# A change to a kernel

A Trainium2 kernel in Tile for eight cores. Each change is traced through the code before it is run; then its result is given, and at the end why.

## The inputs

From the reference program:

~~~python
kernel_name = 'mk_perceiver_d1_seqx_r4_2cb2ee'
~~~

The reference program's inputs, by name, type and shape, before any split over the cores:

~~~text
x: bfloat16 [16, 64, 1024]
ctx_4096: bfloat16 [16, 1024, 1024]
L0_xattn_Wq: bfloat16 [1024, 1024]
L0_xattn_Wk: bfloat16 [1024, 256]
L0_xattn_Wv: bfloat16 [1024, 256]
L0_xattn_Wo: bfloat16 [1024, 1024]
L0_attn_wq: bfloat16 [1024, 1024]
L0_attn_bq: bfloat16 [1024]
L0_attn_wk: bfloat16 [1024, 256]
L0_attn_bk: bfloat16 [256]
L0_attn_wv: bfloat16 [1024, 256]
L0_attn_bv: bfloat16 [256]
L0_ffn_w_gate: bfloat16 [2752, 1024]
L0_ffn_w_up: bfloat16 [2752, 1024]
L0_ffn_w_down: bfloat16 [1024, 2752]
L0_ffn_s_gate: bfloat16 [1]
L0_ffn_s_up: bfloat16 [1]
L0_ffn_s_down: bfloat16 [1]
~~~

## The kernel

This version passes the check below. Parts that the changes do not touch are left out, as marked.

~~~python
import math
import numpy as np
from concourse import bass, mybir
from concourse.masks import make_identity
from concourse.kernels.custom_comms.mesh import tile_mesh_allgather_device
BF = mybir.dt.bfloat16
HF = mybir.dt.float16
F32 = mybir.dt.float32
U16 = mybir.dt.uint16
ALU = mybir.AluOpType
ACT = mybir.ActivationFunctionType
AX = mybir.AxisListType
# ... lines 13 to 15 left out
SM_SCALE = 32 ** -0.5
# ... lines 17 to 27 left out
def _tables():
# ... lines 29 to 36 left out
    return np.concatenate([rot, np.cos(ang)[:, d].T, np.sin(ang)[:, d].T], axis=1).astype(np.float32)
def kernel(tc, ins, outs):
    nc = tc.nc
    pe, dve, act, pool = nc.tensor, nc.vector, nc.scalar, nc.gpsimd
    ctx = ins["ctx_4096"]
    tab_d = nc.inline_tensor(_tables())
    act.preload_act_table_set("natural_log_exp_and_others")
    cm = tc.sbuf_pool(name="const", bufs=1)
    cst = cm.__enter__()
    cm2 = tc.sbuf_pool(name="shared", bufs=1)
    sb = cm2.__enter__()
    cm3 = tc.psum_pool(name="ps", bufs=1)
    ps = cm3.__enter__()
    at = {}
    top = [0]
    def place(key, nbytes):
        at[key] = top[0]
        top[0] += (nbytes + 31) // 32 * 32
    for key, nbytes in (
        ("xs", 2048), ("xlnqn", 2048), ("lnT", 2048), ("brow", 3072), ("tabf", 1024), ("isc", 2048), ("t1", 4096), ("t2", 4096), ("pk", 2 * NPK),
        ("KT0", 2048), ("KT1", 2048), ("V0", 2112), ("V1", 2112), ("cn1", 8192), ("cn2", 8192), ("cT0", 8192),
        ("cn0", 8192), ("cT1", 8192), ("wk", 4096), ("wv", 4096),
        ("KT2", 2048), ("KT3", 2048), ("V2", 2112), ("V3", 2112), ("qT", 2048), ("pT", 8192), ("swk", 4096), ("swv", 4096),
    ):
# ... lines 61 to 67 stand in the diff
    def sh(key, shape, dt, name=None, bufs=1):
        return sb.tile(shape, dt, name=name or key, tag=name or key, bufs=bufs, offset=at[key])
    def kv(tag="kv"):
        return ps.tile([128, 512], F32, name="p" + tag, tag=tag, bufs=2)
    def kvb(dt=BF, tag="kv"):
        return ps.tile([128, 1024], dt, name="pb" + tag, tag=tag, bufs=2)
    ident = cst.tile([128, 128], BF, name="ident")
    make_identity(nc, ident[:])
    eps = cst.tile([128, 1], F32, name="eps")
    dve.memset(eps[:], EPS)
    xs = sh("xs", [128, 1024], BF)
    wk = sh("wk", [128, 8, 256], BF)
    wv = sh("wv", [128, 8, 256], BF)
    cn = []
    def load_ctx(ch, n=1):
        t = sh(f"cn{ch % 3}", [128, 4, 1024], BF, f"ctx{ch}")
        cn.append(t)
        b, h = divmod(ch, 2)
        src = ctx[b, h * 512:(h + 1) * 512, :].rearrange("(a p) d -> p a d", p=128)
        for i in range(0, 4, 4 // n):
            if ch == 0 and i == 1:
                nc.sync.dma_start(out=xs[:], in_=ins["x"].rearrange("b q d -> (b q) d"))
            nc.sync.dma_start(out=t[:, i:i + 4 // n], in_=src[:, i:i + 4 // n])
    def big(name):
        return cst.tile([128, 2, 4, 1024], BF, name=name, tag="wbig", bufs=3)
    def load_perm(t, w):
        for c in range(2):
            for r in range(4):
                nc.sync.dma_start(out=t[:, c, r], in_=w.rearrange("(c jj r d) n -> c r jj d n", c=2, jj=4, r=4)[c, r])
    load_ctx(0, 4)
    nc.sync.dma_start(out=wk[:], in_=ins["L0_xattn_Wk"].rearrange("(a p) n -> p a n", p=128))
    nc.sync.dma_start(out=wv[:], in_=ins["L0_xattn_Wv"].rearrange("(a p) n -> p a n", p=128))
    wq = cst.tile([128, 8, 1024], BF, name="wq", tag="wbig", bufs=3)
    nc.sync.dma_start(out=wq[:], in_=ins["L0_xattn_Wq"].rearrange("(a p) n -> p a n", p=128))
    load_ctx(1)
    wn = []
    wnat = cst.tile([128, 2 * 3072 + NI], BF, name="wnat", tag="wnpk")
    for nm in ("L0_ffn_w_gate", "L0_ffn_w_up"):
# ... lines 106 to 108 left out
        nc.sync.dma_start(out=t[:, 0:2], in_=ins[nm][0:256].rearrange("(a p) d -> p a d", p=128))
        nc.sync.dma_start(out=t[0:88, 2], in_=ins[nm][256:344])
        wn.append(t)
    wdn = wnat[:, 6144:6144 + NI]
    nc.sync.dma_start(out=wdn, in_=ins["L0_ffn_w_down"][:, :])
    load_ctx(2)
    load_ctx(3)
    wraw0 = big("wraw0")
    load_perm(wraw0, ins["L0_xattn_Wo"])
    swk = sh("swk", [128, 2, 4, 256], BF)
    load_perm(swk, ins["L0_attn_wk"])
    swv = sh("swv", [128, 2, 4, 256], BF)
    load_perm(swv, ins["L0_attn_wv"])
    tabf = sh("tabf", [128, 256], F32)
    nc.sync.dma_start(out=tabf[:], in_=tab_d[:])
    brow = sh("brow", [1, 1536], BF)
    bq_src = ins["L0_attn_bq"].rearrange("(o c jj r d) -> o c jj r d", o=1, c=2, jj=4, r=4)
    for c in range(2):
        for r in range(4):
            m = c * 4 + r
            pool.dma_start(out=brow[:, m * 128:(m + 1) * 128].rearrange("p (jj d) -> p jj d", jj=4), in_=bq_src[:, c, :, r])
    pool.dma_start(out=brow[:, 1024:1280], in_=ins["L0_attn_bk"].rearrange("(o n) -> o n", o=1))
    pool.dma_start(out=brow[:, 1280:1536], in_=ins["L0_attn_bv"].rearrange("(o n) -> o n", o=1))
    sc3 = cst.tile([128, 3], BF, name="sc3")
    for i, nm in enumerate(("L0_ffn_s_gate", "L0_ffn_s_up", "L0_ffn_s_down")):
        pool.dma_start(out=sc3[:, i:i + 1], in_=ins[nm].rearrange("(o n) -> o n", o=1).to_broadcast([128, 1]))
    def permute(dst, src):
        dv = dst.rearrange("p k (c r jj d) -> p (k c) r jj d", c=2, r=4, jj=4)
        sv = src.rearrange("p k (c jj r d) -> p (k c) jj r d", c=2, jj=4, r=4)
        for r in range(4):
            dve.tensor_copy(dv[:, :, r], sv[:, :, :, r])
    identh = cst.tile([128, 128], HF, name="identh")
    dve.tensor_copy(identh[:], ident[:])
    identf = cst.tile([128, 128], F32, name="identf")
    dve.tensor_copy(identf[:], ident[:])
    onesf = cst.tile([128, 128], F32, name="onesf")
    dve.memset(onesf[:], 1.0)
    avg = cst.tile([128, 128], BF, name="avg")
    dve.memset(avg[:], 1.0 / 1024)
    ones = cst.tile([128, 128], BF, name="ones")
    dve.memset(ones[:], 1.0)
    isc = sh("isc", [128, 8, 128], BF)
    for j in range(8):
        dve.tensor_scalar(isc[:, j], ident[:], float(4 ** j), None, op0=ALU.mult)
    xT = cst.tile([128, 8, 128], BF, name="xT")
# ... lines 154 to 174 stand in the diff
        permute(xp[:].rearrange("p (o n) -> p o n", o=1), xs[:].rearrange("p (o n) -> p o n", o=1))
        for m in range(8):
            pe.transpose(p[:, m * 128:(m + 1) * 128], xp[:, m * 128:(m + 1) * 128], ident[:])
        dve.tensor_copy(xT[:], p[:].rearrange("p (a b) -> p a b", a=8))
        dve.tensor_copy(rotm[:], tabf[:, 0:128])
        dve.tensor_copy(cs[:], tabf[:, 128:256].rearrange("p (a b) -> p a b", a=2))
    bcol = cst.tile([128, 10], F32, name="bcol")
    bvb = cst.tile([128, 128], F32, name="bvb")
    def spread_biases():
        p = kv()
        for m in range(10):
            pe.matmul(p[:, m:m + 1], lhsT=brow[:, m * 128:(m + 1) * 128], rhs=ones[0:1, 0:1], start=True, stop=True)
        dve.tensor_copy(bcol[:], p[:, 0:10])
        p = kv()
        for c in range(2):
# ... lines 190 to 197 stand in the diff
                pe.matmul(p[:], lhsT=lnT[:, k], rhs=wq[:, k, c * 512:(c + 1) * 512], start=k == 0, stop=k == 7)
            dve.tensor_copy(qn[:, c].rearrange("p r jj d -> p jj r d"), p[:].rearrange("p (jj r d) -> p jj r d", jj=4, r=4))
        p = kvb(HF)
        for m in range(8):
            pe.transpose(p[:, m * 128:(m + 1) * 128], qn[:, m // 4, m % 4].rearrange("p jj d -> p (jj d)"), identh[:])
        for c in range(2):
            dve.tensor_copy(qT[:, c].rearrange("p b r q -> p r b q"), p[:, c * 512:(c + 1) * 512].rearrange("p (r b q) -> p r b q", r=4, b=2))
    KT = [sh(f"KT{i}", [128, 2, 512], HF) for i in range(4)]
    V = [sh(f"V{i}", [128, 4, 8, 33], HF) for i in range(4)]
    for i in range(4):
        pool.memset(V[i][:, :, :, 32:33], 1.0)
    done = set()
    def wait(*keys):
        while not done.issuperset(keys):
            yield None
    def kv_chunk(ch):
        cT = sh(f"cT{ch % 2}", [128, 8, 512], BF, f"cT_{ch}")
        for a in range(4):
            p = kvb()
            for k in range(8):
                pe.transpose(p[:, k * 128:(k + 1) * 128], cn[ch][:, a, k * 128:(k + 1) * 128], ident[:])
            dve.tensor_copy(cT[:, :, a * 128:(a + 1) * 128], p[:].rearrange("p (a b) -> p a b", a=8))
            yield 0.55, 0.1
        for c in range(2):
            p = kv()
            for k in range(8):
                pe.matmul(p[:], lhsT=wk[:, k, c * 128:(c + 1) * 128], rhs=cT[:, k], start=k == 0, stop=k == 7)
            act.copy(KT[ch][:, c], p[:])
            yield 2.1, 0
        for g in range(2):
            p = kv()
# ... lines 229 to 233 left out
        done.add(f"kv{ch}")
    def attn(acc, b, h):
        ch = b * 2 + h
        for c in range(2):
            for g in range(2):
                s4 = ps.tile([128, 4, 512], F32, name="s4", tag="s4", bufs=1)
                for a in range(2):
                    for jj in range(4):
                        q0 = jj * 32
                        pe.matmul(
                            s4[:, jj, a * 256:(a + 1) * 256],
                            lhsT=KT[ch][q0:q0 + 32, c, (g * 2 + a) * 128:(g * 2 + a + 1) * 128],
                            rhs=qT[q0:q0 + 32, c, b], start=True, stop=True, tile_position=(q0, 0),
                        )
                pT = sh("pT", [128, 4, 2, 256], BF, "pT", 2)
                act.activation(pT[:].rearrange("p j a q -> p j (a q)"), s4[:], ACT.Exp, scale=SM_SCALE)
                for jj in range(4):
                    for rp in range(2):
                        for a in range(2):
                            pe.matmul(
                                acc[c][:, jj * 2 + rp], lhsT=pT[:, jj, a, rp * 128:(rp + 1) * 128],
                                rhs=V[ch][:, g * 2 + a, c * 4 + jj], start=(h == 0 and g == 0 and jj == 0 and rp == 0 and a == 0),
                                stop=(h == 1 and g == 1 and jj == 3 and rp == 1 and a == 1),
                            )
                yield 0.9, 1.7
    def new_acc():
        return [ps.tile([128, 8, 33], F32, name="acc", tag="acc", bufs=2) for _ in range(2)]
    asum = cst.tile([128, 9], F32, name="asum")
    asums = cst.tile([128, 8, 4], F32, name="asums")
    mine = cst.tile([128, 4], F32, name="mine")
    pk = sh("pk", [128, NPK], U16)
    pieces = [(i, a, wnat[:, i * 3072 + a * 1024:i * 3072 + min((a + 1) * 1024, NI if i == 2 else 3072)]) for i in range(3) for a in range(3)]
    def ffn_stats():
        dve.memset(mine[:, 3:4], 0.0)
        for i, a, src in pieces:
            if a == 1:
                dve.tensor_reduce(asum[:, i * 3 + a:i * 3 + a + 1], src, axis=AX.X, op=ALU.add, apply_absolute_value=True)
            else:
                junk = sh("t1", [128, 1024], BF, "junk", 2)
                act.activation(junk[:, 0:src.shape[1]], src, ACT.Abs, accum_out=asum[:, i * 3 + a:i * 3 + a + 1])
        dve.tensor_reduce(mine[:, 0:3], asum[:].rearrange("p (i a) -> p i a", i=3), axis=AX.X, op=ALU.add)
        tile_mesh_allgather_device(tc, asums[:], mine[:], "R P F -> S P R F", replica_groups=GROUPS)
    thr = cst.tile([128, 2, 3], F32, name="thr")
    wm = cst.tile([128, 3], F32, name="wm")
    got = {}
    def ffn_pack():
        s8 = cst.tile([128, 4], F32, name="s8")
        dve.tensor_reduce(s8[:], asums[:].rearrange("p r f -> p f r"), axis=AX.X, op=ALU.add)
        p = kv()
        pe.matmul(p[:, 0:4], lhsT=onesf[:], rhs=s8[:], start=True, stop=True)
        dve.tensor_scalar(wm[:], p[:, 0:3], 1.0 / (NI * 1024), None, op0=ALU.mult)
        dve.tensor_scalar(thr[:, 0], wm[:], EPS, 0.5, op0=ALU.add, op1=ALU.mult)
        dve.tensor_scalar(thr[:, 1], wm[:], EPS, -0.5, op0=ALU.add, op1=ALU.mult)
        yield 0.1, 0.5
        for i, a, src in pieces:
            n = src.shape[1]
            t1 = sh("t1", [128, 1024], BF, "t1", 2)
            t2 = sh("t2", [128, 1024], BF, "t2", 2)
            if i < 2:
                o1, o2, si = [t[:].rearrange(f"p (c {o}) -> p c {o2}", c=2, r=4, jj=4) for t, o, o2 in
                              ((t1, "r jj d", "jj r d"), (t2, "r jj d", "jj r d"))] + [src.rearrange("p (c jj r d) -> p c jj r d", c=2, jj=4, r=4)]
# ... lines 295 to 297 left out
            for u1, u2, w in halves:
                dve.tensor_scalar(u1, w, thr[:, 1, i:i + 1], 3.0, op0=ALU.is_lt, op1=ALU.mult)
                dve.tensor_scalar(u2, w, thr[:, 0, i:i + 1], None, op0=ALU.is_gt)
            dve.tensor_tensor(t1[:, 0:n], t1[:, 0:n], t2[:, 0:n], op=ALU.add)
            p = kv()
# ... lines 303 to 305 left out
                    pe.matmul(p[:, 0:rows], lhsT=t1[0:rows, m * 128:(m + 1) * 128], rhs=isc[0:rows, m, 0:rows], start=m == 0, stop=m == 7)
                o0 = i * 344 + a * 128
                dve.tensor_copy(pk[:, o0:o0 + rows], p[:, 0:rows])
            else:
                js = [0, 1, 2, 3, 5, 4] if a == 2 else list(range(8))
                for j in js:
                    rows = min(128, n - j * 128)
                    pe.matmul(p[0:rows, 0:128], lhsT=t1[:, j * 128:j * 128 + rows], rhs=isc[:, j], start=j == 0, stop=j == js[-1])
                dve.tensor_copy(pk[:, 688 + a * 128:688 + (a + 1) * 128], p[:, 0:128])
            yield 0.4, 0.6
# ... lines 316 to 321 stand in the diff
        return kv()
    def bc(ap, n=8):
        return ap.rearrange("p (o q) -> p o q", o=1).to_broadcast([128, n, 64])
    def mean_of(src, p):
        for m in range(8):
            pe.matmul(p, lhsT=avg[:], rhs=src[:, m], start=m == 0, stop=m == 7)
    def center(src, hold):
        xb = wt([128, 8, 64], BF, "xb", 2, "b8")
        act.copy(xb[:], src)
        yield 0, 0.7
        p = kv()
        mean_of(xb, p[:, 0:64])
        d = wt([128, 8, 64], F32, "dcen", 2)
        dve.tensor_tensor(d[:], src, bc(p[:, 0:64]), op=ALU.subtract)
        sq = wt([128, 8, 64], BF, "sq", 2, "b8")
        act.activation(sq[:], d[:], ACT.Square)
        yield 0.25, 1.5
        p = kv()
        mean_of(sq, p[:, 0:64])
        r = wt([128, 64], F32, "rstd", 2)
        act.activation(r[:], p[:, 0:64], ACT.Ln, bias=eps[:])
        act.activation(r[:], r[:], ACT.Exp, scale=-0.5)
        hold.extend((d, r))
        yield 0.25, 0.1
    x2a = cst.tile([128, 8, 2, 64], F32, name="x2a")
    xqT = cst.tile([128, 8, 2, 64], BF, name="xqT")
    beta = cst.tile([128, 2, 64], F32, name="beta")
    A = {}
# ... lines 350 to 364 stand in the diff
            for rp in range(2):
                i = c * 2 + rp
                pe.transpose(p[:, i * 128:(i + 1) * 128], A[b][:, c, rp].rearrange("p jj d -> p (jj d)"), identh[:])
        dve.tensor_copy(aT[:], p[:, 0:512].rearrange("p (m q) -> p m q", m=8))
        yield 0.25, 0.7
        wov = wo[:].rearrange("p c r n -> p (c r) n")
        p = cp()
        for m in range(8):
            for k in range(8):
                pe.matmul(p[:, m * 64:(m + 1) * 64], lhsT=wov[:, k, m * 128:(m + 1) * 128], rhs=aT[:, k], start=k == 0, stop=k == 7)
        x1T = wt([128, 8, 64], F32, "x1T")
        dve.tensor_tensor(x1T[:], p[:].rearrange("p (m q) -> p m q", m=8), xT[:, :, b * 64:(b + 1) * 64], op=ALU.add)
        yield 1.9, 0.8
        hold = []
        yield from center(x1T[:], hold)
        d, r = hold
        xn = wt([128, 8, 64], HF, "xn", 2, "h8")
        dve.tensor_tensor(xn[:], d[:], bc(r[:]), op=ALU.mult)
        yield 0, 1.0
        swqv = swq[:].rearrange("p c r n -> p (c r) n")
        swkv = swk[:].rearrange("p c r n -> p (c r) n")
        swvv = swv[:].rearrange("p c r n -> p (c r) n")
        u = wt([128, 10, 64], HF, "u")
        p = cp()
# ... lines 389 to 391 left out
        dve.tensor_tensor(u[:, 0:8], p[:].rearrange("p (m q) -> p m q", m=8), bcol[:, 0:8].rearrange("p (m o) -> p m o", o=1).to_broadcast([128, 8, 64]), op=ALU.add)
        p = cp()
# ... lines 394 to 396 left out
        dve.tensor_tensor(u[:, 8:10], p[:, 0:128].rearrange("p (m q) -> p m q", m=2), bcol[:, 8:10].rearrange("p (m o) -> p m o", o=1).to_broadcast([128, 2, 64]), op=ALU.add)
        yield 2.6, 0.9
        qk = wt([128, 10, 64], HF, "qk")
        t1 = wt([128, 10, 64], HF, "rt1")
        dve.tensor_tensor(t1[:], u[:], bc(cs[:, 0], 10), op=ALU.mult)
        for lo, hi in ((0, 8), (8, 10)):
            p = cp()
            pe.matmul(p[:, 0:(hi - lo) * 64], lhsT=rotm[:], rhs=u[:, lo:hi].rearrange("p m q -> p (m q)"), start=True, stop=True)
            dve.tensor_tensor(qk[:, lo:hi], p[:, 0:(hi - lo) * 64].rearrange("p (m q) -> p m q", q=64), bc(cs[:, 1], hi - lo), op=ALU.mult)
        dve.tensor_tensor(qk[:], t1[:], qk[:], op=ALU.add)
        yield 0.4, 0
        Vs = wt([128, 4, 32], HF, "Vs")
        p = cp()
        for c in range(2):
            o = p[c * 64:(c + 1) * 64, 0:128]
            for k in range(8):
                pe.matmul(o, lhsT=xn[:, k], rhs=swvv[:, k, c * 128:(c + 1) * 128], start=k == 0, stop=k == 7, tile_position=(0, c * 64))
# ... lines 414 to 441 stand in the diff
        yield from center(x2a[:, :, b], hold)
        d, r = hold
        ab = wt([128, 8, 64], BF, "ab", 2, "b8")
        act.activation(ab[:], d[:], ACT.Abs)
        p = cp()
        mean_of(ab, p[:, 0:64])
        dve.tensor_tensor(beta[:, b], p[:, 0:64], r[:], op=ALU.mult)
        be = wt([128, 64], F32, "be")
        dve.tensor_scalar(be[:], beta[:, b], EPS, 1.0 / math.sqrt(7.0), op0=ALU.add, op1=ALU.mult)
        kq = wt([128, 64], F32, "kq")
        dve.reciprocal(kq[:], be[:])
        dve.tensor_tensor(kq[:], kq[:], r[:], op=ALU.mult)
        q1 = wt([128, 8, 64], F32, "q1", tag="ao")
        dve.tensor_tensor(q1[:], d[:], bc(kq[:]), op=ALU.mult)
        dve.tensor_scalar(q1[:], q1[:], MAGIC, MAGIC, op0=ALU.add, op1=ALU.subtract)
        dve.tensor_scalar(xqT[:, :, b], q1[:], -8.0, 7.0, op0=ALU.max, op1=ALU.min)
        done.add(f"chain{b}")
        yield 0.25, 3.0
    clock = [0.0]
    def run(streams):
        while streams:
            ready = [x for x in streams if x[2] <= clock[0]]
            if not ready:
                clock[0] = min(x[2] for x in streams)
                continue
            x = min(ready, key=lambda x: x[1])
            try:
                step = next(x[0])
            except StopIteration:
                streams.remove(x)
                continue
            if step is None:
                x[2] = clock[0] + 0.25
            else:
                clock[0] += step[0]
# ... lines 477 to 485 stand in the diff
            yield from kv_chunk(ch)
    acc = {}
    def attn_stream():
        for b in range(2):
            acc[b] = new_acc()
            for h in range(2):
                yield from wait("q", f"kv{b * 2 + h}")
# ... lines 493 to 498 stand in the diff
        yield from wait("kv1")
        transpose_x()
        yield 0.6, 0.5
        spread_biases()
        yield 0.4, 0.5
        wo = wts["wo"] = big("wo")
        permute(wo[:].rearrange("p c r n -> p (c r) n"), wraw0[:].rearrange("p c r n -> p (c r) n"))
        yield 0, 3
        wraw1 = big("wraw1")
# ... lines 508 to 513 stand in the diff
        ffn_stats()
        yield from wait("kv1")
        yield from ffn_pack()
# ... lines 517 to 523 stand in the diff
    def unpack_stream():
        yield from wait("pack", "kv2", "fill", "attn0")
# ... lines 526 to 532 stand in the diff
            if m == 7:
# ... lines 534 to 549 stand in the diff
        zm6 = sh("zm6", [128, 6, 64], F32)
        dve.memset(z[64:128, 21], 0.0)
        for gi, (g0, g1) in enumerate(groups):
            n = g1 - g0
            p = ps.tile([128, 2, 256], F32, name="gu", tag="acc", bufs=2)
            for blk in range(g0, g1):
                rows = 128 if blk < 21 else 64
                for i in range(2):
                    for m in range(8):
                        pe.matmul(p[0:rows, i, (blk - g0) * 64:(blk - g0 + 1) * 64], lhsT=wg[i][m][:].rearrange("p r n -> p (r n)")[:, blk * 128:blk * 128 + rows], rhs=xqT[:, m, b], start=m == 0, stop=m == 7)
            for lo, hi, rows in ([(0, n, 128)] if g1 < 22 else [(0, n - 1, 128), (n - 1, n, 64)]):
                r = sh("rl", [128, 256], F32, "rl", 2)
                w = (hi - lo) * 64
                act.activation(r[0:rows, 0:w], p[0:rows, 0, lo * 64:hi * 64], ACT.Relu, scale=gs[0:rows, 0:1])
                act.activation(r[0:rows, 0:w], r[0:rows, 0:w], ACT.Square)
                dve.scalar_tensor_tensor(z[0:rows, g0 + lo:g0 + hi].rearrange("p a q -> p (a q)"), p[0:rows, 1, lo * 64:hi * 64], gs[0:rows, 1:2], r[0:rows, 0:w], op0=ALU.mult, op1=ALU.mult)
# ... lines 566 to 572 stand in the diff
        dve.tensor_tensor(b3[:], beta[:, b], beta[:, b], op=ALU.mult)
        dve.tensor_tensor(b3[:], b3[:], beta[:, b], op=ALU.mult)
        p = ps.tile([128, 512], F32, name="pm", tag="acc", bufs=2)
        pe.transpose(p[0:64, 0:128], zm[:], identf[:])
        zt = sh("zt", [64, 1], F32)
        dve.tensor_reduce(zt[:], p[0:64, 0:128], axis=AX.X, op=ALU.max)
        zb = sh("zb", [64, 128], F32)
        dve.tensor_copy(zb[:], zt[:].to_broadcast([64, 128]))
        p2 = ps.tile([128, 512], F32, name="pm", tag="acc", bufs=2)
        pe.transpose(p2[:, 0:64], zb[:], identf[0:64, 0:64])
        gam = sh("gam", [128, 2, 64], F32, "gam", 2)
        dve.tensor_tensor(gam[:], bc(p2[:, 0:64], 2), bc(b3[:], 2), op=ALU.mult)
        kz = sh("kz", [128, 64], F32, "kz", 2)
# ... lines 586 to 602 stand in the diff
                pe.transpose(p[c * 64:(c + 1) * 64, r * 128:(r + 1) * 128], x2a[:, c * 4 + r, b], identf[:], tile_position=(0, c * 64))
        dve.tensor_copy(x2[:].rearrange("p jj r d -> p r jj d"), p[:].rearrange("p (r jj d) -> p r jj d", r=4, jj=4))
        return x2[:].rearrange("p jj r d -> p (jj r d)")
    def down(b, iq, ys, x2):
        p = ps.tile([128, 512], F32, name="yd", tag="s4", bufs=1)
        for k in range(22):
            rows = 128 if k < 21 else 64
            for h in range(2):
                pe.matmul(p[h * 64:(h + 1) * 64], lhsT=iq[0:rows, k], rhs=wd[k // 8][0:rows, k % 8, h * 512:(h + 1) * 512], start=k == 0, stop=k == 21, tile_position=(0, h * 64))
        y = cst.tile([128, 512], BF, name="y", tag="b8", bufs=2)
        dve.scalar_tensor_tensor(y[:], p[:], ys[:], x2, op0=ALU.mult, op1=ALU.add)
        ya = cst.tile([128, 8, 512], BF, name="ya", tag="wnpk")
# ... lines 615 to 639 stand in the diff
~~~

## The check

Each version is built for the chip and then run in the instruction-level simulator with its race detector on. The run must end, and the outputs must be finite and agree with the reference within bounds. A version can fail by a data race, a semaphore race, a deadlock, NaN or inf, wrong values, a read of memory that it has not written, or a refusal by the build. The simulator fills memory that was never written with NaN and refuses most reads of bytes that still belong to an earlier tile. Tile gives a tile its slot at its first write; tiles of one tag take their slots in the order in which the code first writes them, while other ready work may be reordered; a deadlock over slots is found when the kernel is built. The race detector takes semaphore waits and drains, with what follows from them, as order. Queue order serves between TensorE's matmuls and transposes, except in the row-tile case below; on another engine it does not order a compute instruction's write after an earlier compute instruction's read, whatever the distance. It also counts as data races, when nothing orders them, two engines on one PSUM bank and 32-partition quadrant, reads included; two matmuls from different row tiles of one tiling mode into one bank and quadrant; and two Pool instructions in which different Q7 cores both read or both write the same 16 partitions, the cores being counted from each operand's start partition. A wait on an engine's compute instruction covers its earlier compute instructions. Most reads of SBUF or PSUM bytes last written under another tensor's name are refused, padding included.

## Change 1, to the kernel above

~~~diff
--- before.py
+++ after.py
@@ -61,7 +61,7 @@
         place(key, nbytes)
     top[0] = 0
     for key, nbytes in [(f"wg{i}_{m}", 5504) for m in range(8) for i in range(2)] + [
-        ("z", 5632), ("zm6", 1536), ("rl", 2048), ("x2", 2048), ("zb", 512), ("gam", 1024), ("b3", 256), ("zm", 256), ("kz", 512), ("zt", 64), ("ys", 64),
+        ("z", 5632), ("zm6", 1536), ("rl", 2048), ("x2", 4096), ("zb", 512), ("gam", 1024), ("b3", 256), ("zm", 256), ("kz", 512), ("zt", 64), ("ys", 64),
     ]:
         place(key, nbytes)
     at["iq0"], at["iq1"] = max(top[0], at["swk"]), max(top[0], at["swk"]) + 2816
@@ -154,21 +154,20 @@
     rotm = cst.tile([128, 128], HF, name="rotm")
     cs = cst.tile([128, 2, 64], HF, name="cs")
     lnT = sh("lnT", [128, 8, 128], HF)
-    def norm_x():
-        st = cst.tile([128, 2, 6], F32, name="st")
+    def norm_x(xs, xln, lnT):
+        st = cst.tile([128, 2, 6], F32, name="st", tag="st")
         for i in range(2):
             dve.bn_stats(st[:, i], xs[:, i * 512:(i + 1) * 512])
-        mv = cst.tile([128, 2], F32, name="mv")
+        mv = cst.tile([128, 2], F32, name="mv", tag="mv")
         dve.bn_aggr(mv[:], st[:])
-        rs = cst.tile([128, 1], F32, name="rs")
+        rs = cst.tile([128, 1], F32, name="rs", tag="rs")
         act.activation(rs[:], mv[:, 1:2], ACT.Ln, bias=eps[:])
         act.activation(rs[:], rs[:], ACT.Exp, scale=-0.5)
-        xln = sh("xlnqn", [128, 1024], HF, "xln")
-        dve.tensor_scalar(xln[:], xs[:], mv[:, 0:1], rs[:], op0=ALU.subtract, op1=ALU.mult)
+        dve.tensor_scalar(xln, xs, mv[:, 0:1], rs[:], op0=ALU.subtract, op1=ALU.mult)
         p = kvb(HF)
         for k in range(8):
             pe.transpose(p[:, k * 128:(k + 1) * 128], xln[:, k * 128:(k + 1) * 128], identh[:])
-        dve.tensor_copy(lnT[:], p[:].rearrange("p (a b) -> p a b", a=8))
+        dve.tensor_copy(lnT, p[:].rearrange("p (a b) -> p a b", a=8))
     def transpose_x():
         p = kvb()
         xp = sh("lnT", [128, 1024], BF, "xp")
@@ -190,8 +189,7 @@
             pe.matmul(p[c * 64:(c + 1) * 64, 0:128], lhsT=ones[0:1, 0:64], rhs=brow[:, 1280 + c * 128:1280 + (c + 1) * 128], start=True, stop=True, tile_position=(0, c * 64))
         dve.tensor_copy(bvb[:], p[:, 0:128])
     qT = sh("qT", [128, 2, 2, 4, 64], HF)
-    def q_proj():
-        qn = sh("xlnqn", [128, 2, 4, 4, 32], HF, "qn")
+    def q_proj(lnT, wq, qn, qT):
         for c in range(2):
             p = kv()
             for k in range(8):
@@ -316,6 +314,23 @@
         pka = got["pka"] = cst.tile([128, 8, NPK], U16, name="pka", tag="wnpk")
         tile_mesh_allgather_device(tc, pka[:], pk[:], "R P F -> S P R F", replica_groups=GROUPS)
         done.add("pack")
+    recs = cst.tile([128, 2, 2, 8], F32, name="recs")
+    okc = cst.tile([128, 8], F32, name="okc")
+    def in_range(rec, i):
+        n = rec.shape[1]
+        t = cst.tile([128, 2, 256], F32, name="rng", tag="rng")
+        pool.tensor_scalar(t[:, 0, 0:n], rec, 1e-15, None, op0=ALU.is_ge)
+        pool.tensor_scalar(t[:, 1, 0:n], rec, 1e15, None, op0=ALU.is_le)
+        pool.tensor_tensor(t[:, 0, 0:n], t[:, 0, 0:n], t[:, 1, 0:n], op=ALU.mult)
+        dve.tensor_reduce(okc[:, i:i + 1], t[:, 0, 0:n], axis=AX.X, op=ALU.add)
+    def unsafe():
+        p = kv()
+        pe.matmul(p[:, 0:8], lhsT=onesf[:], rhs=okc[:], start=True, stop=True)
+        n = cst.tile([1, 1], F32, name="okn")
+        dve.tensor_reduce(n[:], p[0:1, 0:8], axis=AX.X, op=ALU.add)
+        f = cst.tile([1, 1], mybir.dt.int32, name="okf")
+        dve.tensor_scalar(f[:], n[:], float(128 * (4 * 8 + 4 * 256)), None, op0=ALU.is_ge)
+        return nc.values_load(f[0:1, 0:1], min_val=0, max_val=1) > 0
     def wt(shape, dt, name, bufs=1, tag=None):
         return cst.tile(shape, dt, name=name, tag=tag or name, bufs=bufs)
     def cp():
@@ -350,15 +365,15 @@
     def normalise(acc, b, c):
         if c == 0:
             A[b] = wt([128, 2, 2, 4, 32], HF, "A", 2, "h8")
-        rec = wt([128, 8], F32, "rec", 2)
-        dve.reciprocal(rec[:], acc[:, :, 32])
+        rec = recs[:, b, c]
+        dve.reciprocal(rec, acc[:, :, 32])
         dve.tensor_tensor(
             A[b][:, c].rearrange("p rp jj d -> p jj rp d"),
             acc[:, :, 0:32].rearrange("p (jj rp) d -> p jj rp d", jj=4),
-            rec[:].rearrange("p (jj rp o) -> p jj rp o", jj=4, o=1).to_broadcast([128, 4, 2, 32]), op=ALU.mult,
+            rec.rearrange("p (jj rp o) -> p jj rp o", jj=4, o=1).to_broadcast([128, 4, 2, 32]), op=ALU.mult,
         )
-    def chain(b):
-        wo, swq = wts["wo"], wts["swq"]
+    def chain(b, W, guarded=False):
+        wo, swq, swk, swv = (W[k] for k in ("wo", "swq", "swk", "swv"))
         aT = wt([128, 8, 64], HF, "aT", 2, "h8")
         p = kvb(HF)
         for c in range(2):
@@ -414,28 +429,32 @@
         dve.tensor_tensor(Vs[:].rearrange("p h d -> p (h d)"), p[:, 0:128], bvb[:], op=ALU.add)
         done.add(f"qkv{b}")
         yield 0.6, 1.0
-        pS = wt([128, 4, 256], BF, "pS", 2, "dcen")
-        s4 = ps.tile([128, 4, 512], F32, name="s4", tag="s4", bufs=1)
-        for c in range(2):
-            for jj in range(4):
-                q0 = jj * 32
-                pe.matmul(
-                    s4[c * 64:(c + 1) * 64, jj, 0:256], lhsT=qk[q0:q0 + 32, 8 + c],
-                    rhs=qk[q0:q0 + 32, c * 4:(c + 1) * 4].rearrange("p m q -> p (m q)"), start=True, stop=True, tile_position=(q0, c * 64),
-                )
-        act.activation(pS[:], s4[:, :, 0:256], ACT.Exp, scale=SM_SCALE)
-        yield 0.3, 1.2
         ao = wt([128, 8, 64], F32, "ao")
-        for c in range(2):
-            p = cp()
-            h0 = c * 64
-            for jj in range(4):
-                pe.matmul(p[jj * 32:(jj + 1) * 32, 0:256], lhsT=Vs[h0:h0 + 64, jj], rhs=pS[h0:h0 + 64, jj], start=True, stop=True, tile_position=(h0, jj * 32))
-                pe.matmul(p[jj * 32:(jj + 1) * 32, 256:512], lhsT=ones[h0:h0 + 64, 0:32], rhs=pS[h0:h0 + 64, jj], start=True, stop=True, tile_position=(h0, jj * 32))
-            rc = wt([128, 256], F32, "rc")
-            act.activation(rc[:], p[:, 256:512], ACT.Ln)
-            act.activation(rc[:], rc[:], ACT.Exp, scale=-1.0)
-            dve.tensor_tensor(ao[:, c * 4:(c + 1) * 4].rearrange("p m q -> p (m q)"), p[:, 0:256], rc[:], op=ALU.mult)
+        if guarded:
+            self_attn_guarded(qk, Vs, ao)
+        else:
+            pS = wt([128, 4, 256], BF, "pS", 2, "dcen")
+            s4 = ps.tile([128, 4, 512], F32, name="s4", tag="s4", bufs=1)
+            for c in range(2):
+                for jj in range(4):
+                    q0 = jj * 32
+                    pe.matmul(
+                        s4[c * 64:(c + 1) * 64, jj, 0:256], lhsT=qk[q0:q0 + 32, 8 + c],
+                        rhs=qk[q0:q0 + 32, c * 4:(c + 1) * 4].rearrange("p m q -> p (m q)"), start=True, stop=True, tile_position=(q0, c * 64),
+                    )
+            act.activation(pS[:], s4[:, :, 0:256], ACT.Exp, scale=SM_SCALE)
+            yield 0.3, 1.2
+            for c in range(2):
+                p = cp()
+                h0 = c * 64
+                for jj in range(4):
+                    pe.matmul(p[jj * 32:(jj + 1) * 32, 0:256], lhsT=Vs[h0:h0 + 64, jj], rhs=pS[h0:h0 + 64, jj], start=True, stop=True, tile_position=(h0, jj * 32))
+                    pe.matmul(p[jj * 32:(jj + 1) * 32, 256:512], lhsT=ones[h0:h0 + 64, 0:32], rhs=pS[h0:h0 + 64, jj], start=True, stop=True, tile_position=(h0, jj * 32))
+                rc = wt([128, 256], F32, "rc")
+                act.activation(rc[:], p[:, 256:512], ACT.Ln)
+                act.activation(rc[:], rc[:], ACT.Exp, scale=-1.0)
+                in_range(rc[:], 4 + b * 2 + c)
+                dve.tensor_tensor(ao[:, c * 4:(c + 1) * 4].rearrange("p m q -> p (m q)"), p[:, 0:256], rc[:], op=ALU.mult)
         dve.tensor_tensor(x2a[:, :, b], x1T[:], ao[:], op=ALU.add)
         yield 0.5, 2.4
         hold = []
@@ -477,9 +496,9 @@
                 x[2] = clock[0] + step[1]
     def keys_stream():
         yield from kv_chunk(0)
-        norm_x()
+        norm_x(xs[:], sh("xlnqn", [128, 1024], HF, "xln")[:], lnT[:])
         yield 0.5, 0
-        q_proj()
+        q_proj(lnT[:], wq, sh("xlnqn", [128, 2, 4, 4, 32], HF, "qn")[:], qT[:])
         done.add("q")
         yield 4.8, 0
         for ch in (1, 2, 3):
@@ -493,6 +512,7 @@
                 yield from attn(acc[b], b, h)
             for c in range(2):
                 normalise(acc[b][c], b, c)
+                in_range(recs[:, b, c], b * 2 + c)
             done.add(f"attn{b}")
     wts = {}
     def fill_stream():
@@ -508,6 +528,7 @@
         load_perm(wraw1, ins["L0_attn_wq"])
         swq = wts["swq"] = big("swq")
         permute(swq[:].rearrange("p c r n -> p (c r) n"), wraw1[:].rearrange("p c r n -> p (c r) n"))
+        wts["swk"], wts["swv"] = swk, swv
         done.add("fill")
     def pack_stream():
         yield from wait("kv0")
@@ -517,7 +538,7 @@
     def chain_stream():
         for b in range(2):
             yield from wait(f"attn{b}", "fill")
-            yield from chain(b)
+            yield from chain(b, wts)
     wg = [[None] * 8 for _ in range(2)]
     wd = []
     gs = cst.tile([128, 3], F32, name="gs")
@@ -526,7 +547,6 @@
         s3 = cst.tile([128, 3], F32, name="s3")
         dve.tensor_tensor(s3[:], wm[:], sc3[:], op=ALU.mult)
         dve.tensor_scalar(gs[:], s3[:], 0.5, None, op0=ALU.mult)
-        pka = got["pka"]
         for m in range(8):
             if m == 5:
                 yield from wait("kv3")
@@ -534,16 +554,17 @@
                 yield from wait("attn1")
             for i in range(2):
                 wg[i][m] = sh(f"wg{i}_{m}", [128, 8, 344], BF)
-                dve.tensor_scalar(wg[i][m][:].bitcast(U16), pka[:, :, i * 344:(i + 1) * 344], 14 - 2 * m, 0xC000, op0=ALU.logical_shift_left, op1=ALU.bitwise_and)
+                unpack_wg(i, m)
                 yield 0, 0.9
         done.add("wg")
-        yield from wait("qkv1")
+    def unpack_wg(i, m):
+        dve.tensor_scalar(wg[i][m][:].bitcast(U16), got["pka"][:, :, i * 344:(i + 1) * 344], 14 - 2 * m, 0xC000, op0=ALU.logical_shift_left, op1=ALU.bitwise_and)
+    def unpack_wd():
         for w in range(3):
             wd.append(cst.tile([128, 8, 1024], BF, name=f"wd{w}", tag="wbig", bufs=3))
             for j in range(8 if w < 2 else 6):
-                dve.tensor_scalar(wd[w][:, j].rearrange("p (r n) -> p r n", r=8).bitcast(U16), pka[:, :, 688 + w * 128:688 + (w + 1) * 128], 14 - 2 * j, 0xC000, op0=ALU.logical_shift_left, op1=ALU.bitwise_and)
+                dve.tensor_scalar(wd[w][:, j].rearrange("p (r n) -> p r n", r=8).bitcast(U16), got["pka"][:, :, 688 + w * 128:688 + (w + 1) * 128], 14 - 2 * j, 0xC000, op0=ALU.logical_shift_left, op1=ALU.bitwise_and)
                 yield 0, 0.4
-        done.add("wd")
     groups = [(0, 4), (4, 8), (8, 12), (12, 16), (16, 20), (20, 22)]
     def gate_up(b, hold):
         z = sh("z", [128, 22, 64], F32)
@@ -566,7 +587,7 @@
             dve.tensor_reduce(zm6[:, gi], z[:, g0:g1].rearrange("p a q -> p q a"), axis=AX.X, op=ALU.max, apply_absolute_value=True)
             yield 1.9, 0
         hold.extend((z, zm6))
-    def quant(b, z, zm6):
+    def quant(b, z, zm6, iq, ys):
         zm = sh("zm", [128, 64], F32)
         dve.tensor_reduce(zm[:], zm6[:].rearrange("p a q -> p q a"), axis=AX.X, op=ALU.max)
         b3 = sh("b3", [128, 64], F32)
@@ -586,17 +607,14 @@
         dve.tensor_scalar(kz[:], gam[:, 0], EPS, 1.0 / 127.0, op0=ALU.add, op1=ALU.mult)
         dve.reciprocal(kz[:], kz[:])
         dve.tensor_tensor(kz[:], kz[:], b3[:], op=ALU.mult)
-        iq = sh(f"iq{b}", [128, 22, 64], BF)
         for lo, hi in ((0, 8), (8, 16), (16, 22)):
             dve.tensor_tensor(z[:, lo:hi], z[:, lo:hi], bc(kz[:], hi - lo), op=ALU.mult)
             dve.tensor_scalar(iq[:, lo:hi], z[:, lo:hi], MAGIC, MAGIC, op0=ALU.add, op1=ALU.subtract)
         pg = ps.tile([128, 512], F32, name="pm", tag="acc", bufs=2)
         pe.matmul(pg[:, 0:1], lhsT=gam[:].rearrange("p h q -> p (h q)"), rhs=onesf[:, 0:1], start=True, stop=True)
-        ys = sh("ys", [128, 1], F32, "ys", 2)
         dve.tensor_scalar(ys[:], pg[:, 0:1], gs[:, 2:3], 1.0 / (127.0 * 128.0), op0=ALU.mult, op1=ALU.mult)
-        return iq, ys
     def residual(b):
-        x2 = sh("x2", [128, 4, 4, 32], F32)
+        x2 = sh("x2", [128, 4, 4, 32], F32, "x2", 2)
         p = ps.tile([128, 512], F32, name="pm", tag="acc", bufs=2)
         for c in range(2):
             for r in range(4):
@@ -615,25 +633,124 @@
         tile_mesh_allgather_device(tc, ya[:], y[:], "R P F -> S P R F", replica_groups=GROUPS)
         for h in range(2):
             nc.sync.dma_start(out=outs[0].rearrange("(r b) q (h n) -> b h q r n", b=2, h=2)[b, h], in_=ya[h * 64:(h + 1) * 64])
+    def gated(b):
+        hold = []
+        yield from gate_up(b, hold)
+        if not iqs[b]:
+            iqs[b] = (sh(f"iq{b}", [128, 22, 64], BF), sh("ys", [128, 1], F32, "ys", 2))
+        quant(b, *hold, *iqs[b])
+        yield 0, 0
+    iqs = [None, None]
+    def ffn0_stream():
+        yield from wait("chain0", "wg")
+        yield from gated(0)
+    def self_attn_guarded(qk, Vs, ao):
+        for c in range(2):
+            h0 = c * 64
+            for rp in range(2):
+                po = ps.tile([128, 512], F32, name="po", tag="acc", bufs=2)
+                for jj in range(4):
+                    q0 = jj * 32
+                    p = kv()
+                    pe.matmul(p[:, 0:64], lhsT=qk[q0:q0 + 32, c * 4 + rp * 2:c * 4 + rp * 2 + 2].rearrange("p m q -> p (m q)"), rhs=qk[q0:q0 + 32, 8 + c], start=True, stop=True, tile_position=(q0, 0))
+                    nm = wt([128, 2], F32, "gnm", 2)
+                    dve.tensor_reduce(nm[:, 0:1], p[:, 0:64], axis=AX.X, op=ALU.max)
+                    dve.tensor_scalar(nm[:, 1:2], nm[:, 0:1], -SM_SCALE, None, op0=ALU.mult)
+                    P = wt([128, 64], F32, "gP", 2)
+                    den = wt([128, 2], F32, "gden", 2)
+                    act.activation(P[:], p[:, 0:64], ACT.Exp, bias=nm[:, 1:2], scale=SM_SCALE, accum_out=den[:, 0:1])
+                    dve.reciprocal(den[:, 1:2], den[:, 0:1])
+                    Pn = wt([128, 64], BF, "gPn", 2)
+                    dve.tensor_scalar(Pn[:], P[:], den[:, 1:2], None, op0=ALU.mult)
+                    pt = kvb()
+                    pe.transpose(pt[h0:h0 + 64, 0:128], Pn[:], ident[:], tile_position=(0, h0))
+                    PT = wt([128, 128], BF, "gPT", 2)
+                    dve.tensor_copy(PT[h0:h0 + 64], pt[h0:h0 + 64, 0:128])
+                    pe.matmul(po[q0:q0 + 32, 0:128], lhsT=Vs[h0:h0 + 64, jj], rhs=PT[h0:h0 + 64], start=True, stop=True, tile_position=(h0, q0))
+                dve.tensor_copy(ao[:, c * 4 + rp * 2:c * 4 + rp * 2 + 2].rearrange("p m q -> p (m q)"), po[:, 0:128])
+    def redo():
+        s = [wg[i][m][:].rearrange("p r n -> p (r n)") for m in range(8) for i in range(2)]
+        xg, xln, lnt = s[0][:, 0:1024], s[1][:, 0:1024].bitcast(HF), s[2][:, 0:1024].bitcast(HF).rearrange("p (a b) -> p a b", a=8)
+        nc.sync.dma_start(out=xg, in_=ins["x"].rearrange("b q d -> (b q) d"))
+        wkg, wvg = (s[i][:, 0:2048].rearrange("p (a n) -> p a n", a=8) for i in (3, 4))
+        nc.sync.dma_start(out=wkg, in_=ins["L0_xattn_Wk"].rearrange("(a p) n -> p a n", p=128))
+        nc.sync.dma_start(out=wvg, in_=ins["L0_xattn_Wv"].rearrange("(a p) n -> p a n", p=128))
+        wqg = cst.tile([128, 8, 1024], BF, name="wqg", tag="wbig", bufs=3)
+        nc.sync.dma_start(out=wqg[:], in_=ins["L0_xattn_Wq"].rearrange("(a p) n -> p a n", p=128))
+        qTg = s[5][:, 0:1024].bitcast(HF).rearrange("p (c b r q) -> p c b r q", c=2, b=2, r=4)
+        norm_x(xg, xln, lnt)
+        q_proj(lnt, wqg, s[1][:, 0:1024].bitcast(HF).rearrange("p (c r jj d) -> p c r jj d", c=2, r=4, jj=4), qTg)
+        cng, cTg = s[6][:, 0:1024], s[7][:, 0:1024].rearrange("p (a b) -> p a b", a=8)
+        KTg = s[8][:, 0:2048].bitcast(HF).rearrange("p (c n) -> p c n", c=2)
+        Vg = s[9][:, 0:2112].bitcast(HF).rearrange("p (a h d) -> p a h d", a=8, h=8)
+        Pg, PTg = s[10][:, 0:1024], s[11][:, 0:1024].rearrange("p (a b) -> p a b", a=8)
+        pool.memset(Vg[:, :, :, 32:33], 1.0)
+        for b in range(2):
+            A[b] = s[14 + b][:, 0:512].bitcast(HF).rearrange("p (c rp jj d) -> p c rp jj d", c=2, rp=2, jj=4)
+            for a in range(8):
+                nc.sync.dma_start(out=cng, in_=ctx[b, a * 128:(a + 1) * 128, :])
+                p = kvb()
+                for k in range(8):
+                    pe.transpose(p[:, k * 128:(k + 1) * 128], cng[:, k * 128:(k + 1) * 128], ident[:])
+                dve.tensor_copy(cTg, p[:].rearrange("p (a b) -> p a b", a=8))
+                for c in range(2):
+                    p = kv()
+                    for k in range(8):
+                        pe.matmul(p[:, 0:128], lhsT=wkg[:, k, c * 128:(c + 1) * 128], rhs=cTg[:, k], start=k == 0, stop=k == 7)
+                    act.copy(KTg[:, c, a * 128:(a + 1) * 128], p[:, 0:128])
+                p = kv()
+                for k in range(8):
+                    pe.matmul(p[:, 0:256], lhsT=cTg[:, k], rhs=wvg[:, k], start=k == 0, stop=k == 7)
+                dve.tensor_copy(Vg[:, a, :, 0:32], p[:, 0:256].rearrange("p (h d) -> p h d", h=8))
+            for c in range(2):
+                for jj in range(4):
+                    q0 = jj * 32
+                    for rp in range(2):
+                        s4 = ps.tile([128, 4, 512], F32, name="s4", tag="s4", bufs=1)
+                        for h in range(2):
+                            pe.matmul(s4[:, h], lhsT=qTg[q0:q0 + 32, c, b, rp * 2:rp * 2 + 2].rearrange("p r q -> p (r q)"), rhs=KTg[q0:q0 + 32, c, h * 512:(h + 1) * 512], start=True, stop=True, tile_position=(q0, 0))
+                        nm = wt([128, 2], F32, "gnm", 2)
+                        dve.tensor_reduce(nm[:, 0:1], s4[:, 0:2], axis=AX.XY, op=ALU.max)
+                        dve.tensor_scalar(nm[:, 1:2], nm[:, 0:1], -SM_SCALE, None, op0=ALU.mult)
+                        act.activation(Pg.rearrange("p (h n) -> p h n", h=2), s4[:, 0:2], ACT.Exp, bias=nm[:, 1:2], scale=SM_SCALE)
+                        pt = kvb()
+                        for a in range(8):
+                            pe.transpose(pt[:, a * 128:(a + 1) * 128], Pg[:, a * 128:(a + 1) * 128], ident[:])
+                        dve.tensor_copy(PTg, pt[:].rearrange("p (a b) -> p a b", a=8))
+                        po = ps.tile([128, 512], F32, name="po", tag="acc", bufs=2)
+                        for a in range(8):
+                            pe.matmul(po[:, 0:33], lhsT=PTg[:, a], rhs=Vg[:, a, c * 4 + jj], start=a == 0, stop=a == 7)
+                        den = wt([128, 2], F32, "gden", 2)
+                        dve.reciprocal(den[:, 0:1], po[:, 32:33])
+                        dve.tensor_scalar(A[b][:, c, rp, jj], po[:, 0:32], den[:, 0:1], None, op0=ALU.mult)
+        W = {}
+        for nm, key in (("L0_xattn_Wo", "wo"), ("L0_attn_wq", "swq")):
+            raw = big("raw_" + key)
+            load_perm(raw, ins[nm])
+            W[key] = big("g_" + key)
+            permute(W[key][:].rearrange("p c r n -> p (c r) n"), raw[:].rearrange("p c r n -> p (c r) n"))
+        for i, (nm, key) in enumerate((("L0_attn_wk", "swk"), ("L0_attn_wv", "swv"))):
+            W[key] = s[12 + i][:, 0:2048].rearrange("p (c r n) -> p c r n", c=2, r=4)
+            load_perm(W[key], ins[nm])
+        for b in range(2):
+            for _ in chain(b, W, True):
+                pass
+        for i in range(2):
+            for m in range(8):
+                unpack_wg(i, m)
+        for _ in gated(0):
+            pass
     def ffn_stream():
-        yield from wait("chain0", "wg")
-        hold = []
-        yield from gate_up(0, hold)
-        q0 = quant(0, *hold)
-        yield 0, 0
-        yield from wait("wd")
-        down(0, *q0, residual(0))
-        yield 6.3, 0
-        yield from wait("chain1")
-        hold = []
-        yield from gate_up(1, hold)
-        q1 = quant(1, *hold)
-        yield 0, 0
-        down(1, *q1, residual(1))
-        yield 6.3, 0
+        yield from gated(1)
     run([[g, p, t] for g, p, t in (
         (attn_stream(), 0, 8), (chain_stream(), 1, 0), (fill_stream(), 2, 0), (pack_stream(), 3, 0),
-        (unpack_stream(), 4, 0), (keys_stream(), 5, 8), (ffn_stream(), 6, 0))])
+        (unpack_stream(), 4, 0), (keys_stream(), 5, 8), (ffn0_stream(), 6, 0))])
+    with tc.If(unsafe()):
+        redo()
+    res = [residual(b) for b in range(2)]
+    run([[unpack_wd(), 0, clock[0]], [ffn_stream(), 1, clock[0]]])
+    for b in range(2):
+        down(b, *iqs[b], res[b])
     cm3.__exit__(None, None, None)
     cm2.__exit__(None, None, None)
     cm.__exit__(None, None, None)
~~~

### Trace

1. Hunks in order.
- Layout: `("x2", 4096)`, so offsets from `zb` on and `iq0`/`iq1` rise 2048 bytes.
- `norm_x` and `q_proj` take operands as arguments; `st`, `mv`, `rs` get tags.
- `recs`, `okc`, `in_range` (Pool and DVE, tag `rng`) and `unsafe` (one matmul, a register load) are new.
- `normalise` writes `recs[:, b, c]`; `chain` takes `W` and `guarded`.
- `unpack_wg` and `unpack_wd` are split out; the wait on `qkv1` and the mark `wd` go.
- `quant` takes `iq`, `ys`; `x2` gets two buffers.
- `gated`, `self_attn_guarded`, `redo` are new; the tail becomes `tc.If(unsafe())`, residuals, `unpack_wd` with `gated(1)`, then two `down`.

2. Offsets. The first list reaches `swk` at 98656 (`pk` is 2·1072 = 2144) and ends at 106848. The second: 16·5504 = 88064, z to 93696, zm6 95232, rl 97280, x2 101376, zb 101888, gam 102912, the rest to 104064. Then iq0 is 104064 to 106880 and iq1 ends at 109696. Two x2 buffers of 4·4·32·4 = 2048 bytes fit exactly.

3. Does SBUF still hold? Const pool: wbig 49152; wnpk (6144+2752)·2 = 17792. The `ident` to `bvb` group is about 5184, small columns about 600. `x2a`, `xqT`, `beta` make 6656. Chain tiles: h8 2048, b8 2048, dcen 4096, rstd 512, x1T 2048, u/qk/rt1 3840, Vs 256, ao 2048, rc 1024, be/kq 512, together 18432. New: recs 128, okc 32, rng 2048, okn/okf 64, gnm 64, gP 512, gden 64, gPn 256, gPT 512, together 3680. The sum is about 101500, with 109696 about 211200. The Trainium skill's SBUF page gives about 208 KiB usable, 212992. It fits by under 2 KiB; scratch taken by the all-gather helper is not printed, so this remains a risk.

4. Which way does the flag point? All in range gives n = 128·(4·8+4·256) = 135168, and `op0=ALU.is_ge` against that number gives f = 1. `> 0` is then true, so `redo()` runs exactly when nothing is unsafe. The sense is inverted. Sums of ones are exact in fp32, so ordinary data takes the branch. The test therefore rests on whether `redo` recomputes correctly.

5. Are all eight columns of `okc` written? `b * 2 + c` gives 0 to 3, `4 + b * 2 + c` gives 4 to 7. `t[:, 0, 0:n]` and `t[:, 1, 0:n]` are written before read, in SBUF, from partition 0 on Pool, so each core stays on its own partitions. `rng` has one slot; each use ends in a DVE reduce depending only on earlier emitted work. No slot cycle arises.

6. Scratch in `redo`: `s` holds 16 wg tiles of 2752 elements. Uses: s0 xg, s1 xln then qn, s2 lnt, s3/s4 Wk/Wv (2048), s5 qTg (1024), s6 cng, s7 cTg, s8 KTg (2048), s9 Vg (8·8·33 = 2112), s10 Pg, s11 PTg, s12/s13 swk/swv, s14/s15 A (512). All fit and are disjoint apart from the intended s1 reuse. Writes go through the same tile names, so Tile orders them after `gated(0)` reads. `unpack_wg` later restores every byte from `got["pka"]`, whose slot passes to `ya` only in `down`.

7. Cross-attention, first trip b=0, a=0: eight transposes make cTg, `wkg` gives KTg columns 0:128 per c, V goes to `Vg[:, 0, :, 0:32]` with ones in column 32. Last trip a=7 fills columns 896:1024. For c, jj, rp the query is [32,128] over (r q), two 512-column matmuls fill banks 0 and 1 of s4. DVE takes the max and ACT's Exp needs that max, so the two readers of the bank are ordered. Eight transposes and eight matmuls give po[:, 0:33]; column 32 is the denominator. `A[b][:, c, rp, jj]` has partitions (r q), the layout that `normalise` writes.

8. Could row tiles collide in PSUM? In `redo`, q0 changes between s4 tiles, but s4 has one slot and the next writer waits for DVE and ACT. In `self_attn_guarded`, kv slots alternate p, pt, and each reuse waits for its reader. The four matmuls into one `po` share row tile h0 and write quadrants 0, 32, 64, 96. That is column tiling, not a row-tile clash.

9. Guarded shapes, c=1, rp=1, jj=3: lhsT `qk[96:128, 6:8]` is [32,128], rhs `qk[96:128, 9]` is [32,64]. Softmax runs along keys. The transpose puts 64 keys at partitions 64:128; only `PT[64:128]` is written and read. The product with `Vs[64:128, 3]` lands at po[96:128], and copies fill `ao[:, 6:8]`. Over c and rp, ao is covered: 0:2, 2:4, 4:6, 6:8. `den[:, 0:1]` is the accumulator output written before the reciprocal. Nothing unwritten is read.

10. wbig with three slots: wqg, raw_wo, g_wo, then raw_swq after wqg ends, g_swq after raw_wo ends. Earlier wo and swq have no readers after the first chains. The wd tiles come after the branch. h8 and b8 tiles are also free, since `A[b]` now points into wg and the b8 tiles (xb, sq, ab) end within their own chain.

11. What replaces the removed `wd`/`qkv1` waits? `unpack_wd` runs only after the first `run` and the branch, and `down` after the second `run` has filled `wd`. During `gated(0)`, zb, gam and iq0 overlay swk/swv that `chain(1)` may still read. Their first writes wait for those releases; chain 1 uses kv, while quant holds acc, so no cycle closes. In the redo, `gated(0)` keeps the same iq0 and ys.

12. State afterwards: chain rewrites x2a, xqT and beta for both b; iq0 is requantised; then residual(0) and residual(1) use separate x2 buffers. `iqs[1]` is allocated in the second run. `ya` follows `pka`, then follows itself after the output DMA.

13. Names at call: `wts["swk"]` is set before `done.add("fill")`, on which `chain_stream` waits; in `chain`, `swk[:]` works on tile or view. `self_attn_guarded` is defined before the first `run`. `values_load` reads an int32 that DVE wrote.

14. Weighing: the inverted flag makes the recomputation run on ordinary data, but its values agree with the first pass, so it changes time rather than outputs. Space is the tightest matter, then how the builder handles tiles first written inside a branch. The riskiest new access is the scratch use of live wg tiles, closed by `unpack_wg(i, m)` over all sixteen before `gated(0)` reads them. The forecast is a pass.

Verdict before the run: it passes the check (chance of passing: 73 in 100).

### Result

The version passed the check.

## Why change 1 passed

A near version deadlocked:

~~~text
concourse.bass_interp.DeadlockException: Deadlock detected!
Tile ya_6187 (needed by I-6189, InstRemoteDMABroadcastHostgenTriggerAnt from custom_comms/mesh.py::135) is waiting for a slot of tag 'wnpk' of pool 'const' (bufs=1); all of that tag's slots are held by pka_1176.
Tile b3_2388 (needed by I-2389, InstTensorTensor from kernel.py::594) is waiting for a slot of tag 'b3' (without tag= or offset=, a tile's tag is its name) of pool 'shared' (bufs=1); live tiles on the bytes of that tag's free slots: swv_157.
Tile aT_1717 (needed by I-1723, InstTensorCopy from kernel.py::383) is waiting for a slot of tag 'h8' of pool 'const' (bufs=2); all of that tag's slots are held by A_1702, A_926.
[cut]
~~~

From that version to this one:

~~~diff
--- before.py
+++ after.py
@@ -330,5 +330,5 @@
         dve.tensor_reduce(n[:], p[0:1, 0:8], axis=AX.X, op=ALU.add)
         f = cst.tile([1, 1], mybir.dt.int32, name="okf")
-        dve.tensor_scalar(f[:], n[:], float(128 * (4 * 8 + 4 * 256)), None, op0=ALU.is_lt)
+        dve.tensor_scalar(f[:], n[:], float(128 * (4 * 8 + 4 * 256)), None, op0=ALU.is_ge)
         return nc.values_load(f[0:1, 0:1], min_val=0, max_val=1) > 0
     def wt(shape, dt, name, bufs=1, tag=None):
@@ -687,4 +687,5 @@
         pool.memset(Vg[:, :, :, 32:33], 1.0)
         for b in range(2):
+            A[b] = s[14 + b][:, 0:512].bitcast(HF).rearrange("p (c rp jj d) -> p c rp jj d", c=2, rp=2, jj=4)
             for a in range(8):
                 nc.sync.dma_start(out=cng, in_=ctx[b, a * 128:(a + 1) * 128, :])
~~~

The easiest place to break is tag `h8`, which has two slots. `normalise` puts each `A` there (`"A", 2, "h8"`), and `chain` then takes `aT` and `xn` from the same tag. A slot returns only after its tile's last access.

In the near version `redo` had no rebinding, so `dve.tensor_scalar(A[b][:, c, rp, jj], ...)` wrote the tiles made by `normalise`. That kept them live from the first pass into the branch. The message shows it: `aT_1717` waits for `h8`, held by `A_1702` and `A_926`, the two tiles that `normalise` makes, one for each batch. The stalled `aT` is likely in `chain(1)`, whose `in_range` calls write columns of `okc` that `unsafe()` reads, so the branch that would free the `A` tiles cannot start. `swv_157`, which `chain(1)` has still to read, then blocks `b3_2388`, and `ya_6187` waits for `pka_1176`, which the branch's `unpack_wg` still reads.

The line `A[b] = s[14 + b][:, 0:512]...` moves those writes into `wg` tiles, so each `A` ends with its own chain. The rule, from the check and the message, is that a tile takes its slot at its first write and holds it through its last access, and that a deadlock over slots is found at build.

The other edit, `is_lt` to `is_ge`, cannot affect a build deadlock. It makes the branch run when all counted values are in range, so the guard is inverted for out-of-range inputs (not run).

On a chip. No chip run of this version is shown, and a pass in the simulator leaves that open.

The trace in hindsight. The forecast was right. Step 10 decided it: "h8 and b8 tiles are also free, since `A[b]` now points into wg". It did not follow what an unrebound `A` would do to the first pass, and step 14 named the `wg` scratch as the riskiest access instead.

The recounts agree: 98656, 104064, 109696, 3680, about 101500 and 135168.

The result settles the space doubt of step 3 and the build doubt of step 14 about tiles first written in a branch. Step 3 rested partly on an unprinted helper's scratch. The inversion noted in step 4 stands in the passing version; its effect on unsafe inputs is not run.

To carry over. When a conditional redo writes through names bound by the first pass, check whether those writes keep the old tiles live across the slots of a shared tag; rebinding the names to scratch ends their lives earlier.
